# A change to a kernel

A Trainium2 kernel in raw Bass. Each change is traced through the code before it is run; then its result is given, and at the end why.

## The inputs

From the reference program:

~~~python
kernel_name = 'mk_cond_resid_d1_seqx_r4_8c6c49'
_drawn_inputs = setup_inputs
def setup_inputs(seed: int=0):
    np.random.seed(seed)
    _w = jnp.asarray
    def _rec_inputs():
        import jax
        import jax.numpy as jnp
        _rk = jax.random.key(seed)
        x = -0.0002928 + 1 * jax.random.normal(jax.random.fold_in(_rk, 1), (64, 64, 256), jnp.float32)
        _lenS = 64 - jax.random.randint(jax.random.fold_in(_rk, 7), (64,), 0, max(1, 64 // 4) + 1, jnp.int32)
        _lenS2 = 64 - jax.random.randint(jax.random.fold_in(_rk, 8), (64,), 0, max(1, 64 // 4) + 1, jnp.int32)
        cond_256 = -0.106481 + 1.03144 * jax.random.normal(jax.random.fold_in(_rk, 11), (64, 64), jnp.float32)
        return (x, cond_256)
    x, cond_256 = _rec_inputs()
    def _L0_cond_setup():
        import jax, jax.numpy as jnp
        import numpy as np
        TOP_K = 2
        EPS = 1e-06
        B, S, H, G, E, M = (2, 512, 256, 64, 8, 512)
        key = jax.random.key(seed)
        ks = jax.random.split(key, 16)
        s_h = 1.0 / np.sqrt(H)
        s_g = 1.0 / np.sqrt(G)
        s_m = 1.0 / np.sqrt(M)
        return {'x': jax.random.normal(ks[0], (B, S, H), jnp.float32), 'genre_embed': jax.random.normal(ks[1], (B, 1, G), jnp.float32), 'rms_w': jnp.ones((H,), jnp.float32), 'wg_W': jax.random.normal(ks[2], (H, E), jnp.float32) * s_h, 'wg_b': jnp.zeros((E,), jnp.float32), 'gg_W': jax.random.normal(ks[3], (G, E), jnp.float32) * s_g, 'gg_b': jnp.zeros((E,), jnp.float32), 'W1': jax.random.normal(ks[4], (E, H, M), jnp.float32) * s_h, 'b1': jnp.zeros((E, M), jnp.float32), 'W2': jax.random.normal(ks[5], (E, M, M), jnp.float32) * s_m, 'b2': jnp.zeros((E, M), jnp.float32), 'W3': jax.random.normal(ks[6], (E, M, H), jnp.float32) * s_m, 'b3': jnp.zeros((E, H), jnp.float32)}
    _L0_cond_all = _L0_cond_setup()
    _L0_cond_in = {k: v for k, v in _L0_cond_all.items() if k in ('rms_w', 'wg_W', 'wg_b', 'gg_W', 'gg_b', 'W1', 'b1', 'W2', 'b2', 'W3', 'b3')}
    del _L0_cond_all
    return {'x': x, 'cond_256': cond_256, 'L0_cond_rms_w': _L0_cond_in['rms_w'], 'L0_cond_wg_W': _L0_cond_in['wg_W'], 'L0_cond_wg_b': _L0_cond_in['wg_b'], 'L0_cond_gg_W': _L0_cond_in['gg_W'], 'L0_cond_gg_b': _L0_cond_in['gg_b'], 'L0_cond_W1': _L0_cond_in['W1'], 'L0_cond_b1': _L0_cond_in['b1'], 'L0_cond_W2': _L0_cond_in['W2'], 'L0_cond_b2': _L0_cond_in['b2'], 'L0_cond_W3': _L0_cond_in['W3'], 'L0_cond_b3': _L0_cond_in['b3']}
def setup_inputs(seed=0):
    import zlib
    import numpy as np
    out = dict(_drawn_inputs(seed))
    spreads = {'L0_cond_rms_w': (1.0, 0.2),
     'L0_cond_wg_b': (0.0, 0.1),
     'L0_cond_gg_b': (0.0, 0.1),
     'L0_cond_b1': (0.0, 0.32),
     'L0_cond_b2': (0.0, 0.1),
     'L0_cond_b3': (0.0, 0.1)}
    factors = {}
    for name, (base, spread) in spreads.items():
        noise = np.random.default_rng([zlib.crc32(name.encode()), seed]).standard_normal(out[name].shape)
        drawn = base * np.exp(spread * noise) if base else spread * noise
        out[name] = jnp.asarray(drawn.astype(out[name].dtype))
    for name, factor in factors.items():
        out[name] = (out[name] * factor).astype(out[name].dtype)
    return out
~~~

## The kernel

This version passes the check below. Parts that the changes do not touch are left out, as marked.

~~~python
from contextlib import ExitStack
import concourse.bass as bass
from concourse import mybir
ALU = mybir.AluOpType
ACT = mybir.ActivationFunctionType
AX = mybir.AxisListType
RED = bass.bass_isa.ReduceOp
F32 = mybir.dt.float32
F16 = mybir.dt.float16
I32 = mybir.dt.int32
U32 = mybir.dt.uint32
P = 128
E = 8
H = 256
M = 512
N = 4096
J = N // P
G = 64
KH = H // P
KM = M // P
T = 256
SUB = T // P
TILES = (2 * N - E) // T + E
COLS = TILES * SUB
MAXT = N // T
RING = 3
GROUPS = TILES // RING
assert TILES % RING == 0
CHUNK = 2048
CHUNKS = 2 * E
WE = 2 * CHUNK
W1_AT, W3_AT, W2_AT = 0, KH * M, KH * M + KM * H
STAGES = 3
PRM = 12 + H
TOP_LOG = 15
WSCALE = float(2.0 ** 14)
EPS = 1e-6
FAR = 1 << 20
BATCH = 8
RUN = 4
RUNS = BATCH // RUN
HALF = CHUNK // 2
PEELED = 7 * RING
T_FIRST = 2 * N // T // E
FRONT = 2
PACE = 3
PLACES = 6
PLACE = [0 if q == CHUNKS - 1 else q % PLACES for q in range(CHUNKS)]
BEFORE = [max([p for p in range(q) if PLACE[p] == PLACE[q]], default=None) for q in range(CHUNKS)]
LOWS_AT, SQUARES_AT, SUMS_AT, HIGHS_AT, PARAMETERS_AT = {0: 2, 1: 3}, {}, {}, {}, {0: 1}
for rank in range(FRONT, E):
    begin = PACE * (rank - FRONT)
    SQUARES_AT.update({begin: 2 * rank, begin + 1: 2 * rank + 1})
    SUMS_AT[begin + 2] = rank
    HIGHS_AT.update({begin + 2: 2 * rank, begin + 3: 2 * rank + 1})
    LOWS_AT.update({begin + 3: 2 * rank, begin + 4: 2 * rank + 1})
    PARAMETERS_AT[begin + 3] = rank
    assert begin + 4 <= T_FIRST * rank - 2
assert max(LOWS_AT) < PEELED
SUMS_BEHIND_BATCH = 4
OUT_PARTS = 8
BATCH_OF_EXPERTS = 5
WARM_START = 24
WARM_TILES = 56
WARM_BATCH = 8
BIAS, MANT = 127, 23
XT = 4
FLOOR = 1.5 * 2.0 ** 23 * T
QUAD = 4
Q4 = J // 4
def build_moe(nc, x, small_in, cond_in, weights, b3, out):
    with ExitStack() as ctx:
        def sb(name, shape, dt):
            return ctx.enter_context(nc.sbuf_tensor(name, shape, dt))
        def sem(name):
            return ctx.enter_context(nc.semaphore(name))
        w_hi = sb("w_hi", [P, E * WE], F16)
        w_lo = sb("w_lo", [P, E * WE], F16)
        stage = sb("stage", [P, STAGES, CHUNK], F32)
        prm = sb("prm", [P, E, PRM], F32)
        area = sb("area", [P, J * H], F32)
        ident = sb("ident", [P, P], F32)
# ... lines 83 to 91 left out
        behind = sb("behind", [P, P], F16)
        ones16 = sb("ones16", [P, P], F16)
        iota_c = sb("iota_c", [P, TILES, RUN], F16)
# ... lines 95 to 105 left out
        wsq = sb("wsq", [P, E, 4], F32)
        fsq = sb("fsq", [P, E, 3], F32)
        ones32 = sb("ones32", [P, P], F32)
        act_bias = sb("act_bias", [P, 2], F32)
        unread_late = sb("unread_late", [P, HALF], mybir.dt.bfloat16)
        expo = sb("expo", [P, E, 5], I32)
# ... lines 112 to 130 left out
        def take(cols):
            at[0] += cols
            return area[:, at[0] - cols:at[0]]
# ... lines 134 to 144 left out
        both = take(E * J).bitcast(F16)
        oh1, oh2 = both[:, 0:E * J], both[:, E * J:]
        ex = take(E * J + J)
        sel16 = take(E * J // 2).bitcast(F16)
# ... lines 149 to 167 left out
        def unread(first, n):
            return w_hi[:, first:first + n].bitcast(mybir.dt.bfloat16)
        def chunk_scale(q, a):
            which = 2 if q % 2 else a
            return scale[:, q // 2, which:which + 1]
        xT = w_hi[:, E * WE - XT * 4 * 2 * P:].bitcast(F32).rearrange("p (r c) -> p r c", r=XT)
        gates_t = w_lo[:, 0:4 * P].bitcast(F32).rearrange("p (h c) -> p h c", h=2)
        iota_r = w_lo[:, WE:WE + T * BATCH].rearrange("p (c n) -> p c n", n=BATCH)
        def staged(q):
            place = PLACE[q]
            if place < STAGES:
                return stage[:, place, :]
            part, e = ((w_lo, 7), (w_hi, 7), (w_lo, 6))[place - STAGES]
            return part[:, e * WE:(e + 1) * WE].bitcast(F32)
        def ej(ap):
            return ap.rearrange("p (j e) -> p e j", e=E)
        def je(ap):
            return ap.rearrange("p (j e) -> p j e", e=E)
        def rows(ap):
            return ap.rearrange("p (e j) -> p e j", e=E)
        def by_half(table):
            return table[:, :].rearrange("p (t u) -> p u t", u=SUB)
        def over_j(ap):
            return ap.unsqueeze(1).to_broadcast([P, J, E])
        def over_e(ap):
            return ap.unsqueeze(2).to_broadcast([P, J, E])
        bank = [ctx.enter_context(nc.psum_tensor(f"bank{b}", [P, 512], F32)) for b in range(8)]
        ps_gate, ps_genre = [bank[6][:, h * P:(h + 1) * P] for h in range(2)], bank[7][:, 0:E]
        ps_sums, ps_whole = bank[7][:, 16:19], bank[7][:, 32:48]
        ps_behind, ps_total = bank[4][:, 0:E * J], bank[4][:, E * J:2 * E * J]
        ps_slots = bank[3][:, 0:3 * COLS].rearrange("p (u c) -> p u c", u=SUB)
        ps_h = [[bank[0], bank[1]], [bank[2], bank[3]]]
        ps_x, ps_y = bank[4], bank[5]
        s_const = sem("s_const")
        s_iota = sem("s_iota")
        s_cid = sem("s_cid")
        s_small = sem("s_small")
        s_x = [sem(f"s_x{c}") for c in range(Q4)]
        s_w = [sem(f"s_w{c}") for c in range(PLACES)]
        s_out0 = sem("s_out0")
        s_b3 = [sem(f"s_b3{e}") for e in range(E)]
        s_wgs = sem("s_wgs")
        s_xtp = sem("s_xtp")
# ... lines 211 to 215 left out
        s_ssq = sem("s_ssq")
# ... lines 217 to 220 left out
        s_sum = sem("s_sum")
        s_act = sem("s_act")
        s_whole = sem("s_whole")
        s_pool = sem("s_pool")
        s_wsc = sem("s_wsc")
# ... lines 226 to 230 left out
        s_sel = sem("s_sel")
        s_cnt = sem("s_cnt")
# ... lines 233 to 258 left out
        def wait_lows(engine, q):
            engine.wait_ge(s_low, 2 * (q + 1))
        def wait_staged(engine, q):
            engine.wait_ge(s_w[PLACE[q]], 16 * PLACE[:q + 1].count(PLACE[q]))
        block = ctx.enter_context(nc.Block())
        @block.sync
        def _(sp):
            for c in range(Q4):
                js = J // Q4
                if c == 1:
                    sp.dma_start(packed[:, :], small_in).then_inc(s_small, 16)
                sp.dma_start(area[:, c * js * H:(c + 1) * js * H],
                             x.rearrange("(p j) h -> p (j h)", p=P)[:, c * js * H:(c + 1) * js * H])\
                  .then_inc(s_x[c], 16)
            for n in range(OUT_PARTS):
                rows = slice(n * N // OUT_PARTS, (n + 1) * N // OUT_PARTS)
                sp.dma_start(out[rows, :], x[rows, :]).then_inc(s_out0, 16)
            sp.wait_ge(s_order, 1)
            for e in range(E):
                label = sp.value_load(order[0:1, e:e + 1], min_val=0, max_val=E - 1)
                for q in (2 * e, 2 * e + 1):
                    if q == PLACES:
                        sp.wait_ge(s_xg[1], SUB * 16)
                    if BEFORE[q] is not None:
                        wait_lows(sp, BEFORE[q])
                    sp.dma_start(staged(q), weights[bass.ds(label * 2 + q % 2, 1), :, :].rearrange("c p f -> (c p) f"))\
                      .then_inc(s_w[PLACE[q]], 16)
                sp.dma_start(prm[:, e, 12:PRM], b3[bass.ds(label, 1), :].to_broadcast([P, H])).then_inc(s_b3[e], 16)
        @block.gpsimd
        def _(pool):
            chain = [0]
            def link(ins):
                chain[0] += 1
                ins.then_inc(s_pool, 1)
                pool.wait_ge(s_pool, chain[0])
            link(pool.memset(ident[:, :], 0.0))
            pool.affine_select(out=ident[:, :], in_=ident[:, :], compare_op=ALU.not_equal, fill=1.0,
                               base=0, pattern=[[-1, P]], channel_multiplier=1).then_inc(s_cid, 1)
            link(pool.memset(halves[:, :], -0.5))
            pool.memset(ones16[:, :], 1.0).then_inc(s_const, 1)
            link(pool.memset(ones32[:, :], 1.0))
            link(pool.memset(act_bias[:, 0:1], 1.5 * BIAS))
            link(pool.memset(act_bias[:, 1:2], TOP_LOG * 2.0 ** MANT))
            link(pool.memset(behind[:, :], 0.0))
            pool.affine_select(out=behind[:, :], in_=behind[:, :], compare_op=ALU.is_gt, fill=-1.0,
                               base=0, pattern=[[1, P]], channel_multiplier=-1).then_inc(s_const, 1)
            pool.iota(rank[:, :], pattern=[[-1, E]], base=E, channel_multiplier=0,
                      allow_small_or_imprecise_dtypes=True).then_inc(s_const, 1)
            def power_of_two(to, exponent, square):
                link(pool.tensor_scalar(exponent, square.bitcast(I32), -0.5 * 2.0 ** -MANT, 1.5 * BIAS,
                                        ALU.mult, ALU.add))
                return pool.tensor_scalar(to.bitcast(I32), exponent, float(TOP_LOG), 2.0 ** MANT, ALU.add, ALU.mult)
            def inverse(to, exponent):
                return pool.tensor_scalar(to.bitcast(I32), exponent, -2.0 ** MANT,
                                          (2.0 * BIAS - TOP_LOG) * 2.0 ** MANT, ALU.mult, ALU.add)
            pool.iota(tokv[:, :], pattern=[[1, J]], base=-N // 2, channel_multiplier=J,
                      allow_small_or_imprecise_dtypes=True).then_inc(s_const, 1)
            pool.iota(k_tile[:, :], pattern=[[T, MAXT]], base=0, channel_multiplier=0,
                      allow_small_or_imprecise_dtypes=True).then_inc(s_const, 1)
            pool.iota(i_tile[:, :], pattern=[[1, TILES]], base=0, channel_multiplier=0,
                      allow_small_or_imprecise_dtypes=True).then_inc(s_const, 1)
            def parameters(e):
                label = pool.value_load(order[0:1, e:e + 1], min_val=0, max_val=E - 1)
                one, two = bound[:, e, 0:1], bound[:, e, 1:2]
                w1_sq, w2_sq = fsq[:, e, 0:1], fsq[:, e, 2:3]
                pool.wait_ge(s_wsc, e + 1)
                pool.wait_ge(s_b3[e], 16)
                link(pool.tensor_scalar(one, w1_sq, xmax4, None, ALU.mult))
                link(pool.tensor_tensor(one, one, whole[:, bass.ds(label, 1)], ALU.add))
                link(pool.tensor_tensor(two, one, w2_sq, ALU.mult))
                link(pool.tensor_tensor(two, two, whole[:, bass.ds(label + E, 1)], ALU.add))
                link(power_of_two(scale[:, e, 3:5], expo[:, e, 3:5], bound[:, e, :]))
                link(inverse(inv_scale[:, e, :], expo[:, e, :]))
                c1, c2, c3 = (prm[:, e, c:c + 1] for c in range(3))
                s1, s3, s2, sh1, sh2 = (scale[:, e, c:c + 1] for c in range(5))
                inv_s1, inv_s3, inv_s2, inv_sh1, inv_sh2 = (inv_scale[:, e, c:c + 1] for c in range(5))
                pool.tensor_scalar(c1, sh1, inv_sx, None, ALU.mult)
                pool.tensor_tensor(c2, sh2, inv_sh1, ALU.mult)
                pool.tensor_tensor(c3, inv_sh2, inv_s3, ALU.mult)
                for at, sh in ((0, sh1), (KM, sh2)):
                    link(pool.tensor_tensor(prm[:, e, 4 + at:4 + at + KM],
                                            packed[:, bass.ds(label * (2 * KM) + (KH + KH * E + at), KM)],
                                            sh.to_broadcast([P, KM]), ALU.mult))
                pool.tensor_tensor(c1, c1, inv_s1, ALU.mult)
                return pool.tensor_tensor(c2, c2, inv_s2, ALU.mult)
            def inverse_rms(c):
                js = slice(c * J // 4, (c + 1) * J // 4)
                pool.wait_ge(s_ssq, (c + 1) * J // 4)
                link(pool.tensor_scalar(var[:, js], ssq[:, js], 1.0 / H, EPS, ALU.mult, ALU.add))
                link(pool.tensor_tensor(rstd[:, js], var[:, js], halves[:, js], ALU.pow))
            for c in range(4):
                inverse_rms(c)
            link(pool.tensor_tensor(rms_tmp, rstd, rstd, ALU.mult))
            link(pool.tensor_tensor(rms_tmp, rms_tmp, var, ALU.mult))
            link(pool.tensor_scalar(rms_tmp, rms_tmp, -0.5, 1.5, ALU.mult, ALU.add))
            pool.tensor_tensor(rstd, rstd, rms_tmp, ALU.mult).then_inc(s_rstd, 1)
            pool.iota(iota_r, pattern=[[-1, T], [0, BATCH]], base=0, channel_multiplier=0,
                      allow_small_or_imprecise_dtypes=True).then_inc(s_iota, 1)
            pool.iota(iota_c[:, :, :], pattern=[[T, TILES], [0, RUN]], base=0, channel_multiplier=0,
                      allow_small_or_imprecise_dtypes=True).then_inc(s_iota, 1)
            pool.wait_ge(s_norm, 1)
            link(pool.partition_all_reduce(xmax_all, xmax, P, RED.max))
            pool.tensor_scalar(xmax4, xmax_all, 4.0, None, ALU.mult)
            link(power_of_two(sx, xexpo, xmax_all))
            link(inverse(inv_sx, xexpo))
            pool.memset(prm[:, :, 3:4], 0.0).then_inc(s_sx, 1)
            pool.wait_ge(s_whole, 1)
            pool.wait_ge(s_order, 1)
            link(parameters(0))
            def copy_columns(to, table, i, signal):
                pool.tensor_copy(to, table[:, bass.ds(i * SUB, SUB)]).then_inc(signal, 1)
            def gather(s, rows):
                for u in range(SUB):
                    pool.indirect_dma_start(
                        out=xg[:, s, u, :], out_offset=None, in_=x,
                        in_offset=bass.IndirectOffsetOnAxis(ap=rows[:, u:u + 1].bitcast(U32), axis=0),
                    ).then_inc(s_xg[s], 16)
            def copy_parameters(i, s):
                e = pool.value_load(etile[0:1, bass.ds(i, 1)], min_val=0, max_val=E - 1)
                pool.tensor_copy(cprm[:, s, :], prm[:, :, :].rearrange("p e c -> p (e c)")
                                 [:, bass.ds(e * PRM, PRM)]).then_inc(s_prm, 1)
            def add_rows(i, s):
                for u in range(SUB):
                    pool.indirect_dma_start(
                        out=out, out_offset=bass.IndirectOffsetOnAxis(ap=cto[:, s, u:u + 1].bitcast(U32), axis=0),
                        in_=yb[:, s, u, :], in_offset=None, bounds_check=N - 1, oob_is_err=False,
                        compute_op=ALU.add,
                    ).then_inc(s_add, 16)
            def step(i, s, first=False, late=None, next2=True, next3=True):
                s2 = (s + 2) % RING
                copy_columns(cto[:, s, :], tab_to, i, s_idx)
                if next3:
                    pool.wait_ge(s_xp, i + 1)
                    copy_columns(cfrom[:, s, :], tab_from, i + 3, s_idx)
                    pool.wait_ge(s_idx, 2 * i + 2)
                    pool.sem_inc(s_own, 1)
                    gather(s, cfrom[:, s, :])
                else:
                    last = TILES - RING
                    pool.wait_ge(s_idx, 2 * last + (i - last) + 1)
                if late is not None:
                    link(parameters(late))
                if next2:
                    copy_parameters(i + 2, s2)
                pool.wait_ge(s_y, 2 * i + 3)
                pool.sem_inc(s_own, 1)
                if not first:
                    pool.wait_ge(s_add, i * SUB * 16)
                    pool.sem_inc(s_own, 1)
                if next2:
                    copy_columns(cw[:, s2, :], tab_w, i + 2, s_cw)
                add_rows(i, s)
# ... lines 411 to 424 left out
            for s in range(RING):
                i = TILES - RING + s
                step(i, s, next2=i + 2 < TILES, next3=False)
            pool.wait_ge(s_add, TILES * SUB * 16)
        @block.scalar
        def _(act):
            act.dma_start(cond_g[:, :], cond_in).then_inc(s_small, 16)
            for j in range(J):
                if j % 4 == 0:
                    act.wait_ge(s_x[j // 4], 16)
                act.activation(unread(j * H, H), x_sb[:, j, :], ACT.Square,
                               accum_out=ssq[:, j:j + 1]).then_inc(s_ssq, 1)
            chain = [0]
            def link(ins):
                chain[0] += 1
                ins.then_inc(s_act, 1)
                act.wait_ge(s_act, chain[0])
            def squares(q):
                wait_staged(act, q)
                for a in range(2):
                    n = 2 * q + a
                    if q < 2 * FRONT:
                        junk = unread(n * HALF, HALF)
                    else:
                        act.wait_ge(s_wsq, n)
                        junk = unread_late[:, :]
                    act.activation(junk, staged(q)[:, a * HALF:(a + 1) * HALF], ACT.Square,
                                   accum_out=wsq[:, q // 2, 2 * (q % 2) + a:2 * (q % 2) + a + 1]).then_inc(s_wsq, 1)
            def weight_scales(e):
                act.wait_ge(s_sum, e + 1)
                if e == 0:
                    act.activation(whole, ps_whole, ACT.Copy).then_inc(s_whole, 1)
                act.activation(fsq[:, e, :], ps_sums, ACT.Copy)
                link(act.activation(expo[:, e, 0:3], ps_sums.bitcast(I32), ACT.Identity,
                                    scale=-0.5 * 2.0 ** -MANT, bias=act_bias[:, 0:1]))
                link(act.activation(scale[:, e, 0:3].bitcast(I32), expo[:, e, 0:3], ACT.Identity,
                                    scale=2.0 ** MANT, bias=act_bias[:, 1:2]))
                act.sem_inc(s_wsc, 1)
            def high_parts(q):
                for a in range(2):
                    half = staged(q)[:, a * HALF:(a + 1) * HALF]
                    ins = act.activation(w_hi[:, q * CHUNK + a * HALF:q * CHUNK + (a + 1) * HALF], half, ACT.Copy,
                                         scale=chunk_scale(q, a))
                    ins.then_inc(s_whi, 1)
            act.wait_ge(s_const, 6)
            act.wait_ge(s_ssq, J)
            act.wait_ge(s_diff, 1)
            act.activation(ex, cand_ex, ACT.Exp).then_inc(s_exp, 1)
# ... lines 473 to 478 left out
            def x_high(i):
                act.wait_ge(s_xp, i + 1)
                act.activation(xt_hi, ps_x[:, :], ACT.Copy, scale=sx).then_inc(s_xhi, 1)
            def activate(i, slot, layer):
                if layer == 0:
                    act.wait_ge(s_prm, i + 1)
                done, signal, to = ((s_l1, s_h1f, h1_32), (s_l2, s_h2f, h2_32))[layer]
                for b in range(2):
                    act.wait_ge(done, 2 * i + b + 1)
                    for a in range(2):
                        m = 2 * b + a
                        act.activation(to[:, m * T:(m + 1) * T], ps_h[layer][b][:, a * T:(a + 1) * T], ACT.Relu,
                                       bias=cprm[:, slot, 4 + 4 * layer + m:5 + 4 * layer + m],
                                       scale=cprm[:, slot, layer:layer + 1]).then_inc(signal, 1)
            def weigh(i, slot):
                act.wait_ge(s_y32, i + 2)
                act.wait_ge(s_cw, i + 1)
                for u in range(SUB):
                    act.activation(yb[:, slot, u, :], y32[:, u * H:(u + 1) * H], ACT.Copy,
                                   scale=cw[:, slot, u:u + 1]).then_inc(s_y, 1)
            def step(i, s, squared=None, high=None, next1=True, next2=True):
                activate(i, s, 1)
                if next1:
                    activate(i + 1, (s + 1) % RING, 0)
                if next2:
                    x_high(i + 2)
                if high is not None:
                    if high % 2 == 0:
                        weight_scales(high // 2)
                    if high // 2 == E - 1:
                        wait_lows(act, 10)
                    high_parts(high)
                if squared is not None:
                    squares(squared)
                weigh(i, s)
# ... lines 514 to 528 left out
        def _(dve):
            chain = [0]
            def link(ins):
                chain[0] += 1
                ins.then_inc(s_dve, 1)
                dve.wait_ge(s_dve, chain[0])
            def low_parts(q):
                for a in range(2):
                    at_w = q * CHUNK + a * HALF
                    dve.wait_ge(s_whi, 2 * q + a + 1)
                    dve.scalar_tensor_tensor(
                        w_lo[:, at_w:at_w + HALF], staged(q)[:, a * HALF:(a + 1) * HALF],
                        chunk_scale(q, a), w_hi[:, at_w:at_w + HALF], ALU.mult, ALU.subtract)\
                        .then_inc(s_low, 1)
# ... lines 543 to 549 left out
            def small_inputs():
                dve.wait_ge(s_small, 2 * 16)
                for k in range(KH):
                    ins = dve.tensor_scalar(wgs[:, k].rearrange("p q c -> p (q c)")[:, 0:QUAD * QUAD * E + QUAD * E]
                                            .rearrange("p (q c) -> p q c", c=QUAD * E + E)[:, :, 0:E],
                                            wg_in[:, k, :].unsqueeze(1).to_broadcast([P, QUAD, E]),
                                            rmsw[:, k:k + 1], None, ALU.mult)
                ins.then_inc(s_wgs, 1)
            def bias_sums():
                bsq = bias_sq[:, 0:64].rearrange("p (l e c) -> p l e c", l=2, e=E)
                link(dve.tensor_tensor(bsq, bias_in.rearrange("p e (l c) -> p l e c", l=2),
                                       bias_in.rearrange("p e (l c) -> p l e c", l=2), ALU.mult))
                link(dve.tensor_reduce(part.rearrange("p (l e) -> p l e", l=2), bsq, AX.X, ALU.add))
                dve.tensor_scalar(part[:, 0:E], part[:, 0:E], 4.0, None, ALU.mult)
                dve.tensor_scalar(part[:, E:], part[:, E:], 2.0, None, ALU.mult).then_inc(s_part, 1)
            def gates_out(h):
                dve.wait_ge(s_gmm, KH * QUAD * (h + 1))
                dve.tensor_copy(gates_t[:, h, :], bank[4 + h][:, 0:P]).then_inc(s_gts, 1)
            for jq in range(Q4):
                for k in range(KH):
                    u = KH * jq + k
                    dve.wait_ge(s_xtp, u + 1)
                    if u >= XT:
                        dve.wait_ge(s_gmm, u - XT + 1)
                    dve.tensor_copy(xT[:, u % XT, :], bank[u % 4][:, :]).then_inc(s_xts, 1)
                if jq == 0:
                    small_inputs()
# ... lines 577 to 584 left out
            for h in range(2):
                js = slice(h * J // 2, (h + 1) * J // 2)
                link(dve.tensor_tensor(
                    je(gate)[:, js, :].rearrange("p (q d) e -> p q d e", q=QUAD),
                    ps_gate[h].rearrange("p (d q e) -> p q d e", d=4, q=QUAD),
                    rstd[:, js].rearrange("p (q d) -> p q d", q=QUAD).unsqueeze(3).to_broadcast([P, QUAD, 4, E]),
                    ALU.mult))
            link(dve.tensor_tensor(je(gate), je(gate), over_j(genre), ALU.add))
            link(dve.tensor_copy(rank16, rank[:, :]))
            def pick(scores, top, onehot):
                link(dve.tensor_reduce(top, je(scores), AX.X, ALU.max))
                link(dve.tensor_tensor(je(cand), je(scores), over_e(top), ALU.is_equal))
                link(dve.tensor_tensor(je(cand), je(cand), over_j(rank16), ALU.mult))
                link(dve.tensor_reduce(r1, je(cand), AX.X, ALU.max))
                link(dve.tensor_tensor(je(onehot), je(cand), over_e(r1), ALU.is_equal))
            pick(gate, m1, oh1)
            link(dve.scalar_tensor_tensor(second, oh1, -3e38, gate, ALU.mult, ALU.add))
            pick(second, m2, oh2)
            dve.tensor_tensor(rows(sel16).rearrange("p e j -> p j e"), je(oh1), je(oh2), ALU.add).then_inc(s_sel, 1)
            dve.tensor_tensor(je(cand_ex[:, 0:E * J]), je(gate), over_e(m1), ALU.subtract)
            dve.tensor_tensor(cand_ex[:, E * J:], m2, m1, ALU.subtract).then_inc(s_diff, 1)
            bias_sums()
            dve.wait_ge(s_ssq, J)
            dve.tensor_reduce(xmax, ssq[:, :], AX.X, ALU.max).then_inc(s_norm, 1)
            dve.wait_ge(s_cnt, 1)
            link(dve.tensor_tensor_scan(running, restart[:, :], ps_total, 0.0, ALU.mult, ALU.add))
            count = rows(running)[:, :, J - 1:J]
            link(dve.tensor_tensor(cmp_n.rearrange("p (e k) -> p e k", e=E), count.to_broadcast([P, E, MAXT]),
                                   k_tile[:, :].unsqueeze(1).to_broadcast([P, E, MAXT]), ALU.is_gt))
            link(dve.tensor_reduce(ntile, cmp_n.rearrange("p (e k) -> p e k", e=E), AX.X, ALU.add))
            link(dve.scalar_tensor_tensor(key, ntile, float(E), rank[:, :], ALU.mult, ALU.add))
            link(dve.tensor_tensor(above, key.unsqueeze(1).to_broadcast([P, E, E]),
                                   key.unsqueeze(2).to_broadcast([P, E, E]), ALU.is_gt))
            dve.tensor_tensor(weighed, above, ntile.unsqueeze(1).to_broadcast([P, E, E]), ALU.mult)
# ... lines 619 to 642 left out
            def experts_of_tiles():
                link(dve.tensor_tensor(cmp_t.rearrange("p (i e) -> p i e", e=E),
                                       i_tile[:, :].unsqueeze(2).to_broadcast([P, TILES, E]),
                                       tile_end.unsqueeze(1).to_broadcast([P, TILES, E]), ALU.is_ge))
                link(dve.tensor_reduce(et_f, cmp_t.rearrange("p (i e) -> p i e", e=E), AX.X, ALU.add))
                link(dve.tensor_scalar(etile[:, :], et_f, float(E - 1), None, ALU.min))
            dve.wait_ge(s_iota, 2)
            for b in range(2 * J // BATCH):
                ns = slice(b * BATCH, (b + 1) * BATCH)
                if b >= 2:
                    dve.wait_ge(s_inv, b - 1)
                dve.tensor_tensor(hot_r[:, b % 2], iota_r, row16[:, ns].unsqueeze(1).to_broadcast([P, T, BATCH]),
                                  ALU.is_equal)
                link(dve.tensor_tensor(hot_c[:, b % 2], iota_c[:, :, :].unsqueeze(1).to_broadcast([P, RUNS, TILES, RUN]),
                                       tile16[:, ns].rearrange("p (g n) -> p g n", n=RUN).unsqueeze(2)
                                       .to_broadcast([P, RUNS, TILES, RUN]), ALU.is_equal))
                for g in range(RUNS):
                    gs = slice(b * BATCH + g * RUN, b * BATCH + (g + 1) * RUN)
                    ins = dve.tensor_tensor(hot_q[:, b % 2, g],
                                            hot_c[:, b % 2, g].unsqueeze(1).to_broadcast([P, 3, TILES, RUN]),
                                            values[:, :, gs].unsqueeze(2).to_broadcast([P, 3, TILES, RUN]), ALU.mult)
                ins.then_inc(s_hot, 1)
                if b == BATCH_OF_EXPERTS:
                    experts_of_tiles()
            dve.wait_ge(s_inv, 2 * J // BATCH)
            inv = ps_slots.rearrange("p u (v t) -> p u v t", v=3)
            link(dve.tensor_scalar(pos_f, inv[:, :, 0, :], 0.0, None, ALU.is_gt))
            link(dve.scalar_tensor_tensor(code, inv[:, :, 0, :], float(N // 2), pos_f, ALU.add, ALU.subtract))
            link(dve.tensor_copy(by_half(tab_from), code))
            dve.sem_inc(s_from, 1)
            for q in range(2):
                low_parts(q)
            def tables():
                link(dve.tensor_scalar(pad, inv[:, :, 0, :], 0.0, float(FAR), ALU.is_equal, ALU.mult))
                dve.tensor_tensor(by_half(tab_to), code, pad, ALU.add)
                link(dve.tensor_copy(wsum, inv[:, :, 2, :]))
                link(dve.tensor_tensor(wsum, wsum, inv[:, :, 1, :], ALU.add))
                dve.tensor_scalar(by_half(tab_w), wsum, 1.0 / WSCALE, None, ALU.mult).then_inc(s_tab, 1)
            def x_low(i):
                dve.wait_ge(s_xhi, i + 1)
                dve.scalar_tensor_tensor(xt_lo, ps_x[:, :], sx, xt_hi, ALU.mult, ALU.subtract).then_inc(s_xs, 1)
            def split(i, layer):
                full, half_done, signal = ((s_h1f, s_h1h, s_h1), (s_h2f, s_h2h, s_h2))[layer]
                h, hi, lo = ((h1_32, h1_hi, h1_lo), (h2_32, h2_hi, h2_lo))[layer]
                for b in range(2):
                    cols = slice(b * 2 * T, (b + 1) * 2 * T)
                    dve.wait_ge(full, 4 * i + 2 * b + 2)
                    dve.tensor_copy(hi[:, cols], h[:, cols]).then_inc(half_done, 1)
                    dve.wait_ge(half_done, 2 * i + b + 1)
                    dve.tensor_tensor(lo[:, cols], h[:, cols], hi[:, cols], ALU.subtract).then_inc(signal, 1)
            def finish(i, slot):
                dve.wait_ge(s_l3, i + 1)
                dve.wait_ge(s_y, 2 * i + 1)
                dve.scalar_tensor_tensor(
                    y32.rearrange("p (u h) -> p u h", u=SUB), ps_y[:, :].rearrange("p (u h) -> p u h", u=SUB),
                    cprm[:, slot, 2:3], cprm[:, slot, 12:PRM].unsqueeze(1).to_broadcast([P, SUB, H]),
                    ALU.mult, ALU.add).then_inc(s_y32, 1)
            def step(i, s, late=None, next1=True, next2=True):
                split(i, 1)
                if next1:
                    split(i + 1, 0)
                if next2:
                    x_low(i + 2)
                if late is not None:
                    low_parts(late)
                finish(i, s)
            dve.wait_ge(s_sx, 1)
            dve.sem_inc(s_y32, 1)
            x_low(0)
            tables()
            split(0, 0)
            x_low(1)
            for i in range(PEELED):
                step(i, i % RING, late=LOWS_AT.get(i))
            with dve.Fori(PEELED // RING, GROUPS - 1, 1) as g:
                for s in range(RING):
                    step(g * RING + s, s)
            for s in range(RING):
                i = TILES - RING + s
                step(i, s, next1=i + 1 < TILES, next2=i + 2 < TILES)
        @block.tensor
        def _(pe):
            def keep_busy(n, operand, unused):
                for _ in range(n):
                    nc.tensor.matmul(unused[:, 0:operand.shape[-1]], operand[:, 0:P], operand, start=True, stop=True)
            def transposes(jq):
                pe.wait_ge(s_x[jq], 16)
                for k in range(KH):
                    u = KH * jq + k
                    if u >= 4:
                        pe.wait_ge(s_xts, u - 3)
                    for d in range(4):
                        ins = nc.tensor.transpose(bank[u % 4][:, d * P:(d + 1) * P],
                                                  x_sb[:, 4 * jq + d, k * P:(k + 1) * P], ident[:, :])
                    ins.then_inc(s_xtp, 1)
            def gates(jq):
                q = jq % QUAD
                for k in range(KH):
                    u = KH * jq + k
                    pe.wait_ge(s_xts, u + 1)
                    for d in range(4):
                        ins = nc.tensor.matmul(bank[4 + jq // QUAD][d * QUAD * E:(d + 1) * QUAD * E, 0:P], wgs[:, k, q, :],
                                               xT[:, u % XT, d * P:(d + 1) * P],
                                               start=(q == 0 and k == 0), stop=(q == QUAD - 1 and k == KH - 1),
                                               tile_position=(0, d * QUAD * E))
                    ins.then_inc(s_gmm, 1)
            def gates_back(h):
                pe.wait_ge(s_gts, h + 1)
                return nc.tensor.transpose(ps_gate[h], gates_t[:, h, :], ident[:, :])
            def weight_sums(e):
                pe.wait_ge(s_wsq, 4 * (e + 1))
                if e == 0:
                    pe.wait_ge(s_part, 1)
                    nc.tensor.matmul(ps_whole, ones32[:, :], part, start=True, stop=True)
                else:
                    pe.wait_ge(s_wsc, e)
                nc.tensor.matmul(ps_sums, ones32[:, :], wsq[:, e, 0:3], start=True, stop=False)
                nc.tensor.matmul(ps_sums[:, 2:3], ones32[:, :], wsq[:, e, 3:4], start=False, stop=True)\
                  .then_inc(s_sum, 1)
            pe.wait_ge(s_const, 1)
            keep_busy(WARM_START, ones16[:, :], bank[7])
            pe.wait_ge(s_cid, 1)
            transposes(0)
            for jq in range(1, Q4):
                transposes(jq)
                if jq == 1:
                    pe.wait_ge(s_wgs, 1)
                    nc.tensor.matmul(ps_genre, cond_s, ggw_s, start=True, stop=True).then_inc(s_genre, 1)
                gates(jq - 1)
                if jq == QUAD + 1:
                    gates_back(0)
            gates(Q4 - 1)
            gates_back(1).then_inc(s_gate, 1)
            pe.wait_ge(s_const, 6)
            pe.wait_ge(s_sel, 1)
            nc.tensor.matmul(ps_behind, behind[:, :], sel16, start=True, stop=True)
            nc.tensor.matmul(ps_total, ones16[:, :], sel16, start=True, stop=True).then_inc(s_cnt, 1)
            keep_busy(WARM_TILES, ones16[:, :], bank[6])
            for b in range(2 * J // BATCH):
                pe.wait_ge(s_hot, b + 1)
                for n in range(BATCH):
                    for u in range(SUB):
                        ins = nc.tensor.matmul(ps_slots[:, u, :], hot_r[:, b % 2, u * P:(u + 1) * P, n],
                                               hot_q[:, b % 2, n // RUN, :, :, n % RUN].rearrange("p v c -> p (v c)"),
                                               start=(b == 0 and n == 0 and u == 0),
                                               stop=(b == 2 * J // BATCH - 1 and n == BATCH - 1 and u == SUB - 1))
                ins.then_inc(s_inv, 1)
                keep_busy(WARM_BATCH, ones16[:, :], bank[6])
                if b == SUMS_BEHIND_BATCH:
                    for e in range(FRONT):
                        weight_sums(e)
            def transpose_x(i, slot, turn):
                pe.wait_ge(s_xg[slot], turn * SUB * 16)
                if not (isinstance(i, int) and i == 0):
                    pe.wait_ge(s_xs, i)
                for k in range(KH):
                    for u in range(SUB):
                        ins = nc.tensor.transpose(ps_x[:, k * T + u * P:k * T + (u + 1) * P],
                                                  xg[:, slot, u, k * P:(k + 1) * P], ident[:, :])
                ins.then_inc(s_xp, 1)
            def weights_at(i):
                return pe.value_load(etile[0:1, bass.ds(i, 1)], min_val=0, max_val=E - 1) * WE
            def layer(w, first, chunks, parts, banks, signal):
                hi, lo = parts
                for m in range(KM):
                    for k in range(chunks):
                        at_w = first + k * M + m * P
                        cols = slice(k * T, (k + 1) * T)
                        for n, (wp, xp) in enumerate(((w_hi, hi), (w_hi, lo), (w_lo, hi))):
                            ins = nc.tensor.matmul(
                                banks[m // 2][:, (m % 2) * T:(m % 2 + 1) * T], wp[:, bass.ds(w + at_w, P)],
                                xp[:, cols], start=(k == 0 and n == 0), stop=(k == chunks - 1 and n == 2))
                    if m % 2:
                        ins.then_inc(signal, 1)
            def layer1(i, w):
                if isinstance(i, int):
                    wait_lows(pe, 2 * min(i // T_FIRST, E - 1) + 1)
                pe.wait_ge(s_xs, i + 1)
                layer(w, W1_AT, KH, (xt_hi, xt_lo), ps_h[0], s_l1)
            def layer2(i, w):
                pe.wait_ge(s_h1, 2 * i + 2)
                layer(w, W2_AT, KM, (h1_hi, h1_lo), ps_h[1], s_l2)
            def layer3(i, w):
                pe.wait_ge(s_h2, 2 * i + 2)
                pe.wait_ge(s_y32, i + 1)
                for u in range(SUB):
                    for k in range(KM):
                        cols = slice(k * T + u * P, k * T + (u + 1) * P)
                        for n, (hp, wp) in enumerate(((h2_hi, w_hi), (h2_hi, w_lo), (h2_lo, w_hi))):
                            ins = nc.tensor.matmul(
                                ps_y[:, u * H:(u + 1) * H], hp[:, cols],
                                wp[:, bass.ds(w + (W3_AT + k * H), H)],
                                start=(k == 0 and n == 0), stop=(k == KM - 1 and n == 2))
                ins.then_inc(s_l3, 1)
            def step(i, s, turn, sums=None, next1=True, next2=True):
                w = weights_at(i)
                layer2(i, w)
                if sums is not None:
                    weight_sums(sums)
                if next1:
                    layer1(i + 1, weights_at(i + 1))
                if next2:
                    transpose_x(i + 2, (s + 2) % RING, turn + (s + 2) // RING + 1)
                layer3(i, w)
            pe.wait_ge(s_from, 1)
            keep_busy(WARM_TILES, ones16[:, :], bank[6])
            transpose_x(0, 0, 1)
            layer1(0, weights_at(0))
            transpose_x(1, 1, 1)
            for i in range(PEELED):
                step(i, i % RING, i // RING, sums=SUMS_AT.get(i))
            wait_lows(pe, CHUNKS - 1)
            with pe.Fori(PEELED // RING, GROUPS - 1, 1) as g:
                for s in range(RING):
                    step(g * RING + s, s, g)
            for s in range(RING):
                i = TILES - RING + s
                step(i, s, GROUPS - 1, next1=i + 1 < TILES, next2=i + 2 < TILES)
def kernel(x, cond_256, L0_cond_rms_w, L0_cond_wg_W, L0_cond_wg_b, L0_cond_gg_W, L0_cond_gg_b,
           L0_cond_W1, L0_cond_b1, L0_cond_W2, L0_cond_b2, L0_cond_W3, L0_cond_b3):
# ... lines 863 to 865 left out
    def chunked(w):
        return w.reshape(w.shape[0] // P, P, w.shape[1]).transpose(1, 0, 2).reshape(P, -1)
# ... lines 868 to 871 left out
        chunks.append(np.concatenate([chunked(w1[e]), chunked(w3[e])], axis=1))
# ... lines 873 to 887 left out
    args = [nc.dram_tensor(f"in_{name}", a.shape, F32, kind="ExternalInput").ap() for name, a in arrays.items()]
    out = nc.dram_tensor("out", (N, H), F32, kind="ExternalOutput").ap()
# ... lines 890 to 893 left out
~~~

## The check

Each version is built for the chip and then run in the instruction-level simulator with its race detector on. The run must end, and the outputs must be finite and agree with the reference within bounds. A version can fail by a data race, a semaphore race, a deadlock, NaN or inf, wrong values, a read of memory that it has not written, or a refusal by the build. The simulator fills memory that was never written with NaN and refuses most reads of bytes that still belong to an earlier tile.

## Change 1, to the kernel above

~~~diff
--- before.py
+++ after.py
@@ -61,10 +61,11 @@
 OUT_PARTS = 8
 BATCH_OF_EXPERTS = 5
 WARM_START = 24
-WARM_TILES = 56
-WARM_BATCH = 8
+WARM_TILES = 64
+WARM_LAYER = 24
 BIAS, MANT = 127, 23
 XT = 4
+POWERS = (0, J // 4, J // 2, 3 * J // 4, 7 * J // 8, J)
 FLOOR = 1.5 * 2.0 ** 23 * T
 QUAD = 4
 Q4 = J // 4
@@ -193,7 +194,8 @@
             return ap.unsqueeze(2).to_broadcast([P, J, E])
         bank = [ctx.enter_context(nc.psum_tensor(f"bank{b}", [P, 512], F32)) for b in range(8)]
         ps_gate, ps_genre = [bank[6][:, h * P:(h + 1) * P] for h in range(2)], bank[7][:, 0:E]
-        ps_sums, ps_whole = bank[7][:, 16:19], bank[7][:, 32:48]
+        ps_sums = [bank[2 if e == 1 else 7][:, 16:19] for e in range(E)]
+        ps_whole = bank[7][:, 32:48]
         ps_behind, ps_total = bank[4][:, 0:E * J], bank[4][:, E * J:2 * E * J]
         ps_slots = bank[3][:, 0:3 * COLS].rearrange("p (u c) -> p u c", u=SUB)
         ps_h = [[bank[0], bank[1]], [bank[2], bank[3]]]
@@ -274,6 +276,10 @@
                 rows = slice(n * N // OUT_PARTS, (n + 1) * N // OUT_PARTS)
                 sp.dma_start(out[rows, :], x[rows, :]).then_inc(s_out0, 16)
             sp.wait_ge(s_order, 1)
+            labels = []
+            def b3_rows(e):
+                sp.dma_start(prm[:, e, 12:PRM], b3[bass.ds(labels[e], 1), :].to_broadcast([P, H]))\
+                  .then_inc(s_b3[e], 16)
             for e in range(E):
                 label = sp.value_load(order[0:1, e:e + 1], min_val=0, max_val=E - 1)
                 for q in (2 * e, 2 * e + 1):
@@ -283,7 +289,11 @@
                         wait_lows(sp, BEFORE[q])
                     sp.dma_start(staged(q), weights[bass.ds(label * 2 + q % 2, 1), :, :].rearrange("c p f -> (c p) f"))\
                       .then_inc(s_w[PLACE[q]], 16)
-                sp.dma_start(prm[:, e, 12:PRM], b3[bass.ds(label, 1), :].to_broadcast([P, H])).then_inc(s_b3[e], 16)
+                labels.append(label)
+                for early in range(FRONT if e == FRONT - 1 else 0):
+                    b3_rows(early)
+                if e >= FRONT:
+                    b3_rows(e)
         @block.gpsimd
         def _(pool):
             chain = [0]
@@ -317,6 +327,10 @@
                       allow_small_or_imprecise_dtypes=True).then_inc(s_const, 1)
             pool.iota(i_tile[:, :], pattern=[[1, TILES]], base=0, channel_multiplier=0,
                       allow_small_or_imprecise_dtypes=True).then_inc(s_const, 1)
+            pool.iota(iota_r, pattern=[[-1, T], [0, BATCH]], base=0, channel_multiplier=0,
+                      allow_small_or_imprecise_dtypes=True).then_inc(s_iota, 1)
+            pool.iota(iota_c[:, :, :], pattern=[[T, TILES], [0, RUN]], base=0, channel_multiplier=0,
+                      allow_small_or_imprecise_dtypes=True).then_inc(s_iota, 1)
             def parameters(e):
                 label = pool.value_load(order[0:1, e:e + 1], min_val=0, max_val=E - 1)
                 one, two = bound[:, e, 0:1], bound[:, e, 1:2]
@@ -342,20 +356,16 @@
                 pool.tensor_tensor(c1, c1, inv_s1, ALU.mult)
                 return pool.tensor_tensor(c2, c2, inv_s2, ALU.mult)
             def inverse_rms(c):
-                js = slice(c * J // 4, (c + 1) * J // 4)
-                pool.wait_ge(s_ssq, (c + 1) * J // 4)
+                js = slice(POWERS[c], POWERS[c + 1])
+                pool.wait_ge(s_ssq, POWERS[c + 1])
                 link(pool.tensor_scalar(var[:, js], ssq[:, js], 1.0 / H, EPS, ALU.mult, ALU.add))
                 link(pool.tensor_tensor(rstd[:, js], var[:, js], halves[:, js], ALU.pow))
-            for c in range(4):
+            for c in range(len(POWERS) - 1):
                 inverse_rms(c)
             link(pool.tensor_tensor(rms_tmp, rstd, rstd, ALU.mult))
             link(pool.tensor_tensor(rms_tmp, rms_tmp, var, ALU.mult))
             link(pool.tensor_scalar(rms_tmp, rms_tmp, -0.5, 1.5, ALU.mult, ALU.add))
             pool.tensor_tensor(rstd, rstd, rms_tmp, ALU.mult).then_inc(s_rstd, 1)
-            pool.iota(iota_r, pattern=[[-1, T], [0, BATCH]], base=0, channel_multiplier=0,
-                      allow_small_or_imprecise_dtypes=True).then_inc(s_iota, 1)
-            pool.iota(iota_c[:, :, :], pattern=[[T, TILES], [0, RUN]], base=0, channel_multiplier=0,
-                      allow_small_or_imprecise_dtypes=True).then_inc(s_iota, 1)
             pool.wait_ge(s_norm, 1)
             link(pool.partition_all_reduce(xmax_all, xmax, P, RED.max))
             pool.tensor_scalar(xmax4, xmax_all, 4.0, None, ALU.mult)
@@ -454,8 +464,8 @@
                 act.wait_ge(s_sum, e + 1)
                 if e == 0:
                     act.activation(whole, ps_whole, ACT.Copy).then_inc(s_whole, 1)
-                act.activation(fsq[:, e, :], ps_sums, ACT.Copy)
-                link(act.activation(expo[:, e, 0:3], ps_sums.bitcast(I32), ACT.Identity,
+                act.activation(fsq[:, e, :], ps_sums[e], ACT.Copy)
+                link(act.activation(expo[:, e, 0:3], ps_sums[e].bitcast(I32), ACT.Identity,
                                     scale=-0.5 * 2.0 ** -MANT, bias=act_bias[:, 0:1]))
                 link(act.activation(scale[:, e, 0:3].bitcast(I32), expo[:, e, 0:3], ACT.Identity,
                                     scale=2.0 ** MANT, bias=act_bias[:, 1:2]))
@@ -600,7 +610,7 @@
             pick(gate, m1, oh1)
             link(dve.scalar_tensor_tensor(second, oh1, -3e38, gate, ALU.mult, ALU.add))
             pick(second, m2, oh2)
-            dve.tensor_tensor(rows(sel16).rearrange("p e j -> p j e"), je(oh1), je(oh2), ALU.add).then_inc(s_sel, 1)
+            dve.tensor_tensor(sel16, oh1, oh2, ALU.add).then_inc(s_sel, 1)
             dve.tensor_tensor(je(cand_ex[:, 0:E * J]), je(gate), over_e(m1), ALU.subtract)
             dve.tensor_tensor(cand_ex[:, E * J:], m2, m1, ALU.subtract).then_inc(s_diff, 1)
             bias_sums()
@@ -664,14 +674,13 @@
                 ins.then_inc(s_hot, 1)
                 if b == BATCH_OF_EXPERTS:
                     experts_of_tiles()
+            low_parts(0)
             dve.wait_ge(s_inv, 2 * J // BATCH)
             inv = ps_slots.rearrange("p u (v t) -> p u v t", v=3)
             link(dve.tensor_scalar(pos_f, inv[:, :, 0, :], 0.0, None, ALU.is_gt))
             link(dve.scalar_tensor_tensor(code, inv[:, :, 0, :], float(N // 2), pos_f, ALU.add, ALU.subtract))
             link(dve.tensor_copy(by_half(tab_from), code))
             dve.sem_inc(s_from, 1)
-            for q in range(2):
-                low_parts(q)
             def tables():
                 link(dve.tensor_scalar(pad, inv[:, :, 0, :], 0.0, float(FAR), ALU.is_equal, ALU.mult))
                 dve.tensor_tensor(by_half(tab_to), code, pad, ALU.add)
@@ -708,8 +717,9 @@
                 finish(i, s)
             dve.wait_ge(s_sx, 1)
             dve.sem_inc(s_y32, 1)
+            tables()
             x_low(0)
-            tables()
+            low_parts(1)
             split(0, 0)
             x_low(1)
             for i in range(PEELED):
@@ -754,10 +764,10 @@
                 if e == 0:
                     pe.wait_ge(s_part, 1)
                     nc.tensor.matmul(ps_whole, ones32[:, :], part, start=True, stop=True)
-                else:
+                elif e > 1:
                     pe.wait_ge(s_wsc, e)
-                nc.tensor.matmul(ps_sums, ones32[:, :], wsq[:, e, 0:3], start=True, stop=False)
-                nc.tensor.matmul(ps_sums[:, 2:3], ones32[:, :], wsq[:, e, 3:4], start=False, stop=True)\
+                nc.tensor.matmul(ps_sums[e], ones32[:, :], wsq[:, e, 0:3], start=True, stop=False)
+                nc.tensor.matmul(ps_sums[e][:, 2:3], ones32[:, :], wsq[:, e, 3:4], start=False, stop=True)\
                   .then_inc(s_sum, 1)
             pe.wait_ge(s_const, 1)
             keep_busy(WARM_START, ones16[:, :], bank[7])
@@ -775,9 +785,8 @@
             gates_back(1).then_inc(s_gate, 1)
             pe.wait_ge(s_const, 6)
             pe.wait_ge(s_sel, 1)
-            nc.tensor.matmul(ps_behind, behind[:, :], sel16, start=True, stop=True)
-            nc.tensor.matmul(ps_total, ones16[:, :], sel16, start=True, stop=True).then_inc(s_cnt, 1)
-            keep_busy(WARM_TILES, ones16[:, :], bank[6])
+            nc.tensor.matmul(rows(ps_behind), behind[:, :], ej(sel16), start=True, stop=True)
+            nc.tensor.matmul(rows(ps_total), ones16[:, :], ej(sel16), start=True, stop=True).then_inc(s_cnt, 1)
             for b in range(2 * J // BATCH):
                 pe.wait_ge(s_hot, b + 1)
                 for n in range(BATCH):
@@ -787,7 +796,6 @@
                                                start=(b == 0 and n == 0 and u == 0),
                                                stop=(b == 2 * J // BATCH - 1 and n == BATCH - 1 and u == SUB - 1))
                 ins.then_inc(s_inv, 1)
-                keep_busy(WARM_BATCH, ones16[:, :], bank[6])
                 if b == SUMS_BEHIND_BATCH:
                     for e in range(FRONT):
                         weight_sums(e)
@@ -816,10 +824,12 @@
                         ins.then_inc(signal, 1)
             def layer1(i, w):
                 if isinstance(i, int):
-                    wait_lows(pe, 2 * min(i // T_FIRST, E - 1) + 1)
+                    wait_lows(pe, 2 * min(i // T_FIRST, E - 1) + (i > 0))
                 pe.wait_ge(s_xs, i + 1)
                 layer(w, W1_AT, KH, (xt_hi, xt_lo), ps_h[0], s_l1)
             def layer2(i, w):
+                if isinstance(i, int) and i == 0:
+                    wait_lows(pe, 1)
                 pe.wait_ge(s_h1, 2 * i + 2)
                 layer(w, W2_AT, KM, (h1_hi, h1_lo), ps_h[1], s_l2)
             def layer3(i, w):
@@ -844,11 +854,13 @@
                 if next2:
                     transpose_x(i + 2, (s + 2) % RING, turn + (s + 2) // RING + 1)
                 layer3(i, w)
+            keep_busy(WARM_TILES, ones16[:, :], bank[6])
             pe.wait_ge(s_from, 1)
-            keep_busy(WARM_TILES, ones16[:, :], bank[6])
             transpose_x(0, 0, 1)
+            keep_busy(WARM_LAYER, ones16[:, :], bank[6])
             layer1(0, weights_at(0))
             transpose_x(1, 1, 1)
+            keep_busy(WARM_LAYER, ones16[:, :], bank[6])
             for i in range(PEELED):
                 step(i, i % RING, i // RING, sums=SUMS_AT.get(i))
             wait_lows(pe, CHUNKS - 1)
~~~

### Trace

1. Hunks in order.
 - Constants: `WARM_TILES` 64, `WARM_LAYER` 24, `POWERS`; `WARM_BATCH` goes.
 - `ps_sums` becomes a list: bank 2 columns 16:19 for e=1, bank 7 otherwise.
 - SP: the `b3` loads of experts 0 and 1 move behind expert 1's weights.
 - Pool: the `iota_r` and `iota_c` writes move before `inverse_rms`, which now has five pieces.
 - ACT: `weight_scales` indexes `ps_sums[e]`.
 - DVE: `sel16` changes layout; `low_parts(0)` moves before the `s_inv` wait, `tables()` before `x_low(0)`, and `low_parts(1)` after it.
 - PE: `weight_sums(1)` drops its `s_wsc` wait; the `ps_behind`/`ps_total` matmuls take new views; `keep_busy` calls move; `layer1(0)` waits for chunk 0 and `layer2(0)` for chunk 1.

2. Constants. TILES = 8184//256 + 8 = 39, GROUPS 13, T_FIRST = 8192//256//8 = 4, J = 32. `POWERS` is 0, 8, 16, 24, 28, 32. Each piece waits `s_ssq` at its own upper bound and covers columns up to it, so all 32 are covered. `s_ssq` rises on ACT activation completions, and ACT is a strict FIFO. Closed.

3. Does `ps_sums[1]` in bank 2 collide with another user? Earlier, bank 2 held x transposes (`bank[u % 4]`), read by the DVE copies. `weight_sums(1)` runs at b=4, after `wait_ge(s_hot, 5)`, and DVE raises `s_hot` long after those copies. `ps_slots` accumulates in bank 3. The `start=True` clears only bank 2's bits, since the Trainium skill's PSUM page bounds the zero region by the bank. So the bank 3 accumulation survives.

4. Is dropping the `s_wsc` wait for e=1 safe? `weight_sums(0)` writes bank 7 and ACT reads bank 7. `weight_sums(1)` writes bank 2, so no reader is disturbed. ACT waits `s_sum` ≥ 2 before reading bank 2, and that increment sits on the last matmul. For e=2, `elif e > 1` waits `s_wsc` ≥ 2, which covers ACT's read of `ps_sums[0]`. Within e=0, `ps_whole` and `ps_sums[0]` share bank 7 in program order, as before.

5. Who next writes bank 2? `layer2(0)` writes `ps_h[1][0]`, after `s_h1` ≥ 2. That comes from `split(0, 0)`, which waits `s_h1f`, raised by ACT's `activate(0, 0, 0)`. ACT's read of `ps_sums[1]` is in `weight_scales(1)`, whose `link` waits for the read. If that call precedes `activate(0, ...)` on ACT, the chain orders it. The call is in left-out lines. `HIGHS_AT` begins at rank 2 at step 0, so ranks 0 and 1 are scaled in ACT's prelude; the order against `activate(0)` is not printed. Nothing printed contradicts it.

6. Bank 6 and the `keep_busy` moves. Its earlier content, `ps_gate`, is read by linked DVE ops before `s_sel`, and PE waits `s_sel` before any bank 6 `keep_busy`. Nobody reads bank 6 later. The removed blocks carried no waits. `ones16` is 128 columns, so each output fits.

7. `sel16` layout. Formerly it was stored as (e j) from `je(oh1)+je(oh2)`; now the flat sum stays in (j e). The matmul reads `ej(sel16)`, [P, 8, 32], with j stepping 8 elements, so the moving stream is e outer, j inner. `rows(ps_behind)` is [P, 8, 32] contiguous. Column e*32+j receives the same value as before. The SP function's local `rows` slice and the `rows` parameter of `gather` do not reach the PE function, which sees the outer helper. Shapes are 256 columns each, within one bank. Another `sel16` reader, if any, would be in left-out lines.

8. Early iotas. `iota_r` fills `w_lo[:, 4096:6144]`; `gates_t` fills 0:512; `unread` and `xT` are in `w_hi`; the staged parts of `w_lo` are experts 6 and 7. No printed user of 4096:6144 comes earlier. DVE waits `s_iota` ≥ 2 before the batches, and `low_parts(2)`, which overwrites 4096 on, is on DVE in step 0. By then the last `hot_r` has been consumed (`s_inv` ≥ 8). The six `s_const` increments keep their order. Closed.

9. `low_parts(0)` before the `s_inv` wait writes `w_lo[:, 0:2048]`. `gates_t` there was read by PE's `gates_back`, complete before the gate values DVE used. `iota_r` is disjoint. The homes of `hot_r`, `hot_c` and `hot_q` are left out; the printed carving makes scratch in `area`.

10. Can `low_parts(0)` now deadlock, since it precedes `s_from`? It waits `s_whi` ≥ 1 and 2, which need `weight_scales(0)`, hence `s_sum` ≥ 1 at PE's b=4. DVE has issued all eight `s_hot` increments by then, so PE gets there. The blocking case would be ACT running `x_high(0)` (needs `s_xp`, PE, `s_from`) before `high_parts(0)`. In the old code, PE's `weight_sums(1)` within the batches waited `s_wsc` ≥ 1, so `weight_scales(0)` was necessarily ahead of `x_high(0)`. `high_parts(0)` belongs naturally beside it, but its line is left out.

11. The rest of the chain. DVE: `s_from`, `s_sx`, `tables()`, `x_low(0)` on `s_xhi` ≥ 1, `low_parts(1)` on `s_whi` ≥ 4, `split(0, 0)`. PE: `transpose_x(0)`, `layer1(0)` on `s_low` ≥ 2 and `s_xs` ≥ 1, `transpose_x(1)` on `s_xs` ≥ 1, then `layer2(0)` on `s_low` ≥ 4 and `s_h1` ≥ 2. No wait on this chain points backwards. `tables()` reads bank 3 before `split(0, 0)`, hence before `layer2(0)` writes bank 3.

12. Are the weaker PE waits enough? W1 is columns 0:1024, W3 1024:2048, W2 2048:4096. Layer 1 uses chunk 0, `s_low` ≥ 2, and layer 2 uses chunk 1, `s_low` ≥ 4. i=1 asks for q=1, i=4 for q=3, i=20 for q=11, as before. Since `low_parts` waits `s_whi`, the high parts are complete too.

13. SP. `labels[0]` stays live across the next `value_load`; PE similarly keeps `w` over `weights_at(i + 1)`. Chunks 0 to 3 have `BEFORE` None, so nothing blocks before the two early `b3_rows`. Experts 2 to 7 each issue theirs once, giving every `s_b3[e]` its 16. q=6 reuses `stage` place 0 after `s_low` ≥ 2, which still implies ACT and DVE finished reading chunk 0.

14. Weighing. No printed line fails. The riskiest new access is `ps_sums[1]` in bank 2, then `low_parts(0)` ahead of `s_from`. The first is closed by the `s_h1` wait in `layer2` if ACT's prelude scales expert 1 before `activate(0)`; the second by the old `s_wsc` argument plus the likely place of `high_parts(0)`. A pass is expected, with a bank 2 race or a hang as remainder.

Verdict before the run: it passes the check (chance of passing: 77 in 100).

### Result

The version passed the check. It also gave the right result on a Trainium2 chip.

## Why change 1 passed

A near version failed with a data race:

~~~text
PsumBankConflict: PSUM bank conflict (core 0): Activation READ(bank7) and the earlier PE WRITE(bank7) both use PSUM bank 7, partitions 0-31, and nothing orders them: the earlier instruction is PE instruction #242 and engine Activation is only synchronized with PE instructions through #240.
Prior Instruction I-3966 :  PE Matmult out=[dt.float32@bank7_set+22:[[512, 128], [1, 1]]] in=[dt.float32@wsq_set+7:[[32, 128], [1, 1]], dt.float32@ones32_set:[[128, 128], [1, 128]]] start_tensor_calc=False stop_tensor_calc=True tile_size=(128, 128) tile_position=(0, 0)  update:S[s_sum]++1
[cut]
~~~

From that version to this one:

~~~diff
--- before.py
+++ after.py
@@ -195,5 +195,5 @@
         bank = [ctx.enter_context(nc.psum_tensor(f"bank{b}", [P, 512], F32)) for b in range(8)]
         ps_gate, ps_genre = [bank[6][:, h * P:(h + 1) * P] for h in range(2)], bank[7][:, 0:E]
-        ps_sums = [bank[7][:, 16 + 4 * n:19 + 4 * n] for n in range(2)]
+        ps_sums = [bank[2 if e == 1 else 7][:, 16:19] for e in range(E)]
         ps_whole = bank[7][:, 32:48]
         ps_behind, ps_total = bank[4][:, 0:E * J], bank[4][:, E * J:2 * E * J]
@@ -465,6 +465,6 @@
                 if e == 0:
                     act.activation(whole, ps_whole, ACT.Copy).then_inc(s_whole, 1)
-                act.activation(fsq[:, e, :], ps_sums[e % 2], ACT.Copy)
-                link(act.activation(expo[:, e, 0:3], ps_sums[e % 2].bitcast(I32), ACT.Identity,
+                act.activation(fsq[:, e, :], ps_sums[e], ACT.Copy)
+                link(act.activation(expo[:, e, 0:3], ps_sums[e].bitcast(I32), ACT.Identity,
                                     scale=-0.5 * 2.0 ** -MANT, bias=act_bias[:, 0:1]))
                 link(act.activation(scale[:, e, 0:3].bitcast(I32), expo[:, e, 0:3], ACT.Identity,
@@ -765,8 +765,8 @@
                     pe.wait_ge(s_part, 1)
                     nc.tensor.matmul(ps_whole, ones32[:, :], part, start=True, stop=True)
-                if e >= 2:
-                    pe.wait_ge(s_wsc, e - 1)
-                nc.tensor.matmul(ps_sums[e % 2], ones32[:, :], wsq[:, e, 0:3], start=True, stop=False)
-                nc.tensor.matmul(ps_sums[e % 2][:, 2:3], ones32[:, :], wsq[:, e, 3:4], start=False, stop=True)\
+                elif e > 1:
+                    pe.wait_ge(s_wsc, e)
+                nc.tensor.matmul(ps_sums[e], ones32[:, :], wsq[:, e, 0:3], start=True, stop=False)
+                nc.tensor.matmul(ps_sums[e][:, 2:3], ones32[:, :], wsq[:, e, 3:4], start=False, stop=True)\
                   .then_inc(s_sum, 1)
             pe.wait_ge(s_const, 1)
~~~

The easiest place to break was `weight_sums`. The old code ran `pe.wait_ge(s_wsc, e)` for every e above 0, so PE could not write expert 1's sums while ACT still read expert 0's. The change drops that wait for e=1. What keeps it right is `bank[2 if e == 1 else 7][:, 16:19]`: PE's e=1 matmuls write bank 2 while ACT may read bank 7.

The near version shows what that line prevents. It kept both sums in bank 7, at columns 16:19 and 20:23, and waited only for `e >= 2`. The message names the PE write `bank7_set+22` from `wsq_set+7`, which is column 22 and expert 1's fourth sum, against an ACT read of bank 7. ACT was synchronized only through PE #240; the write is #242. The two column ranges are disjoint, yet they conflict. The deciding rule is in the message and in the Trainium skill's PSUM page: different engines must be ordered per bank and quadrant, not per address.

For e=2 the return to bank 7 waits `s_wsc` ≥ 2. ACT reads bank 2 only after `s_sum` ≥ 2. Bank 2's next printed writer, `layer2(0)`, waits `s_h1` ≥ 2.

The trace in hindsight. Steps 3 and 4 decided it: bank 2 for expert 1, and `s_wsc` ≥ 2 before bank 7 is written again. Step 4 argued that no reader is disturbed without saying that other columns of bank 7 would not do; the near version shows this.

One detail of step 5 is false: `HIGHS_AT` begins with rank 2 at step 2 (`begin + 2` with `begin` 0), not at step 0, where `SQUARES_AT` begins. Its inference stands, since ranks 0 and 1 are still absent from `HIGHS_AT`. Steps 5 and 10 rested on ACT's left-out prelude, step 9 on the left-out homes of the hot buffers, and step 7 on possible unseen readers of `sel16`. The simulator's pass settles these doubts for the checked run: no race on bank 2, no hang before `s_from`, right values from the new layout. On the chip, the reported fact is a right result.

To carry over. When a change drops a wait between a PE write and another engine's PSUM read, check that the two lie in different banks (or quadrants), since disjoint columns of one bank still conflict; then check the wait that guards each bank's next reuse.
